# Two-layer relational graph convolution with residual and layer normalisation

A Trainium2 kernel in raw Bass, and a series of changes to it. Each change is traced through the code, then its result is given.

The kernel cuts the 80000 sorted edges into 625 tiles of 128; per tile the Pool engine gathers source rows into a 13-slot ring, the vector engine builds a one-hot of destination and edge type in one of four slots, the tensor engine multiplies the two into PSUM, and the vector engine adds the product into `sums`. Each layer runs this as 12 trips of 52 tiles plus one final tile, with indices and keys copied 13 columns at a time into the two-buffer `src_now` and `key_now`. As node tiles of 125 become complete, the scalar engine packs their sums and the tensor engine applies the relation weights between edge multiplies. The first layer's rows go to `hidden` in DRAM; the second layer adds `x` and is normalised by the Pool, scalar and vector engines. Counting semaphores such as `staged`, `keyed`, `landed`, `hot`, `multiplied` and `added` order everything.

## The reference

~~~python
import numpy as np
import jax
import jax.numpy as jnp
def _softmax(x, axis=-1):
    return jax.nn.softmax(x, axis=axis)
def _gelu(x):
    return jax.nn.gelu(x, approximate=True)
def _silu(x):
    return jax.nn.silu(x)
def _sigmoid(x):
    return jax.nn.sigmoid(x)
def _layernorm(x, axis=-1, eps=1e-05):
    m = jnp.mean(x, axis=axis, keepdims=True)
    v = jnp.var(x, axis=axis, keepdims=True)
    return (x - m) / jnp.sqrt(v + eps)
def _scatter_add(tgt, idx, src, axis=0):
    return tgt.at[idx].add(src)
def _segment_sum(src, seg, n):
    return jax.ops.segment_sum(src, seg, n)
kernel_name = 'mk_gnn_resnorm_d1_gnn_r8_d672a9'
def setup_inputs(seed: int=0):
    np.random.seed(seed)
    _w = jnp.asarray
    def _rec_inputs():
        import jax
        import jax.numpy as jnp
        _gk = jax.random.key(seed)
        x = -8.776e-05 + 1 * jax.random.normal(jax.random.fold_in(_gk, 1), (2500, 256), jnp.float32)
        src = jax.random.randint(jax.random.fold_in(_gk, 2), (80000,), 0, 2500, jnp.int32)
        dst = jnp.minimum((2500 * jax.random.uniform(jax.random.fold_in(_gk, 3), (80000,)) ** 2.0).astype(jnp.int32), 19999)
        _o = jnp.argsort(dst, stable=True)
        src = src[_o]
        dst = dst[_o]
        edge_type_8 = jax.random.randint(jax.random.fold_in(_gk, 12), (80000,), 0, 8, jnp.int32)
        return (x, src, dst, edge_type_8)
    x, src, dst, edge_type_8 = _rec_inputs()
    def _L0_gnn_setup():
        import jax, jax.numpy as jnp
        import numpy as np
        N_NODES = 2500
        N_EDGES = 40000
        D = 256
        R = 8
        def _xavier(key, shape):
            fan_in, fan_out = (shape[-2], shape[-1])
            bound = float(np.sqrt(6.0 / (fan_in + fan_out)))
            return jax.random.uniform(key, shape, jnp.float32, -bound, bound)
        def _rgcn_layer(x, W, self_w, b, src, dst, edge_type, num_nodes):
            xW = jnp.einsum('ni,rio->rno', x, W)
            msg = xW[edge_type, src]
            agg = jax.ops.segment_sum(msg, dst, num_segments=num_nodes)
            return agg + x @ self_w + b
        key = jax.random.key(seed)
        ks = jax.random.split(key, 10)
        x = jax.random.normal(ks[0], (N_NODES, D), jnp.float32)
        edge_index = jax.random.randint(ks[1], (2, N_EDGES), 0, N_NODES)
        edge_type = jax.random.randint(ks[2], (N_EDGES,), 0, R)
        W1 = _xavier(ks[3], (R, D, D))
        self_w1 = _xavier(ks[4], (D, D))
        b1 = jnp.zeros((D,), jnp.float32)
        W2 = _xavier(ks[5], (R, D, D))
        self_w2 = _xavier(ks[6], (D, D))
        b2 = jnp.zeros((D,), jnp.float32)
        return {'x': x, 'W1': W1, 'self_w1': self_w1, 'b1': b1, 'W2': W2, 'self_w2': self_w2, 'b2': b2, 'edge_index': edge_index, 'edge_type': edge_type}
    _L0_gnn_all = _L0_gnn_setup()
    _L0_gnn_in = {k: v for k, v in _L0_gnn_all.items() if k in ('W1', 'self_w1', 'b1', 'W2', 'self_w2', 'b2')}
    del _L0_gnn_all
    return {'x': x, 'src': src, 'dst': dst, 'edge_type_8': edge_type_8, 'L0_gnn_W1': _L0_gnn_in['W1'], 'L0_gnn_self_w1': _L0_gnn_in['self_w1'], 'L0_gnn_b1': _L0_gnn_in['b1'], 'L0_gnn_W2': _L0_gnn_in['W2'], 'L0_gnn_self_w2': _L0_gnn_in['self_w2'], 'L0_gnn_b2': _L0_gnn_in['b2']}
def reference(x, src, dst, edge_type_8, L0_gnn_W1, L0_gnn_self_w1, L0_gnn_b1, L0_gnn_W2, L0_gnn_self_w2, L0_gnn_b2):
    import jax
    import jax.numpy as jnp
    def _L0_gnn_ref(x, W1, self_w1, b1, W2, self_w2, b2, edge_index, edge_type):
        import jax, jax.numpy as jnp
        import numpy as np
        N_NODES = 2500
        N_EDGES = 40000
        D = 256
        R = 8
        def _xavier(key, shape):
            fan_in, fan_out = (shape[-2], shape[-1])
            bound = float(np.sqrt(6.0 / (fan_in + fan_out)))
            return jax.random.uniform(key, shape, jnp.float32, -bound, bound)
        def _rgcn_layer(x, W, self_w, b, src, dst, edge_type, num_nodes):
            xW = jnp.einsum('ni,rio->rno', x, W)
            msg = xW[edge_type, src]
            agg = jax.ops.segment_sum(msg, dst, num_segments=num_nodes)
            return agg + x @ self_w + b
        src, dst = (edge_index[0], edge_index[1])
        h = _rgcn_layer(x, W1, self_w1, b1, src, dst, edge_type, N_NODES)
        h = jax.nn.relu(h)
        out = _rgcn_layer(h, W2, self_w2, b2, src, dst, edge_type, N_NODES)
        return out
    edge_index = jnp.stack([src, dst])
    x = _layernorm(x + _L0_gnn_ref(x, L0_gnn_W1, L0_gnn_self_w1, L0_gnn_b1, L0_gnn_W2, L0_gnn_self_w2, L0_gnn_b2, edge_index, edge_type_8), axis=-1)
    return x
_drawn_inputs = setup_inputs
def setup_inputs(seed=0):
    import zlib
    import numpy as np
    out = dict(_drawn_inputs(seed))
    spreads = {'L0_gnn_b1': (0.0, 0.37), 'L0_gnn_b2': (0.0, 0.8)}
    factors = {}
    for name, (base, spread) in spreads.items():
        noise = np.random.default_rng([zlib.crc32(name.encode()), seed]).standard_normal(out[name].shape)
        drawn = base * np.exp(spread * noise) if base else spread * noise
        out[name] = jnp.asarray(drawn.astype(out[name].dtype))
    for name, factor in factors.items():
        out[name] = (out[name] * factor).astype(out[name].dtype)
    return out
~~~

## The kernel

This version passes the check below.

~~~python
from contextlib import ExitStack
import concourse.bass as bass
from concourse import mybir
F32 = mybir.dt.float32
I32 = mybir.dt.int32
U32 = mybir.dt.uint32
ALU = mybir.AluOpType
ACT = mybir.ActivationFunctionType
AX = mybir.AxisListType
def gnn_resnorm(nc, x, src, dst, edge_type, w1, self_w1, b1, w2, self_w2, b2, out):
    N, D = x.shape
    E = src.shape[0]
    R = w1.shape[0]
    P = 128
    HALVES = D // P
    TILES = E // P
    SPAN = 12
    COLS = SPAN * R
    NODES = 125
    NT = N // NODES
    NC = NODES * R
    LP = 125
    LT = TILES // LP
    RING = 13
    BODY = 4 * RING
    LOOPS = TILES // BODY
    REST = TILES - LOOPS * BODY
    STAGINGS = LOOPS * BODY // RING + 2
    LISTED = STAGINGS * RING
    LOAD = 16
    OH = 4
    AHEAD = 2
    HOTS = LOOPS * BODY + AHEAD
    PIECES = 6
    EPS = 1e-5
    ACC = (N + SPAN) * R
    assert HALVES == 2 and TILES * P == E and NT * NODES == N and LP * LT == TILES
    assert REST == 1 and COLS <= P and RING // 2 == PIECES
    with ExitStack() as ctx:
        def sb(name, shape, dt):
            return ctx.enter_context(nc.sbuf_tensor(name, shape, dt))
        def ps(name, shape, dt=F32):
            return ctx.enter_context(nc.psum_tensor(name, shape, dt))
        def sem(name):
            return ctx.enter_context(nc.semaphore(name))
        sums = sb("sums", [P, HALVES, ACC], F32)
        weights = sb("weights", [P, R + 1, HALVES, D], F32)
        rows = sb("rows", [P, RING, D], F32)
        onehot = sb("onehot", [P, OH, COLS], F32)
        packed = sb("packed", [P, HALVES, R, NODES], F32)
        own = sb("own", [NODES, D], F32)
        own_t = sb("own_t", [P, HALVES, NODES], F32)
        result = sb("result", [NODES, D], F32)
        src_col = sb("src_col", [P, LISTED], mybir.dt.uint16)
        key_col = sb("key_col", [P, LISTED], mybir.dt.uint16)
        src_now = sb("src_now", [P, 2, RING], U32)
        key_now = sb("key_now", [P, 2, RING], F32)
        ident = sb("ident", [P, P], F32)
        single = sb("single", [33, TILES + 7], F32)
        offset_row = single[0:1, :].bitcast(I32)
        bias = single[32:33, 0:D]
        ones = single[32:33, D:D + P]
        zero = sb("zero", [P, 1], F32)
        scalars_row = sb("scalars_row", [1, 32], I32)
        shift = sb("shift", [P, 1], F32)
        row_sum = sb("row_sum", [NODES, NT], F32)
        neg_mean = sb("neg_mean", [NODES, NT], F32)
        square_sum = sb("square_sum", [NODES, NT], F32)
        spread = sb("spread", [NODES, NT], F32)
        eps = sb("eps", [NODES, 1], F32)
        one = sb("one", [NODES, 1], F32)
        prep = weights.rearrange("p a b c -> p (a b c)")
        L = LT * P
        dst_list, src_list, typ_list = (prep[0:LP, i * L:(i + 1) * L].bitcast(I32) for i in range(3))
        src_f, key_f = (prep[0:LP, i * L:(i + 1) * L] for i in range(3, 5))
        tile_no = prep[0:NT, 5 * L:5 * L + TILES]
        offsets_nt = prep[0:NT, 5 * L + TILES:5 * L + 2 * TILES].bitcast(I32)
        at = 5 * L + 2 * TILES
        least, most, width = (prep[0:LP, at + i * LT:at + (i + 1) * LT] for i in range(3))
        offset_f = prep[0:LP, at + 3 * LT:at + 4 * LT].bitcast(I32)
        widest = prep[0:LP, at + 4 * LT:at + 4 * LT + 1]
        limit = prep[0:NT, at + 4 * LT + 1:at + 4 * LT + 2]
        last_f = prep[0:NT, at + 4 * LT + 2:at + 4 * LT + 3]
        banks = [ps(f"bank{i}", [P, 512]) for i in range(OH + 4)]
        product = [banks[i][:, 0:HALVES * COLS].rearrange("p (h c) -> p h c", h=HALVES) for i in range(OH)]
        ps_out = banks[OH][0:NODES, 0:D]
        ps_own = banks[OH + 1][:, 0:HALVES * NODES].rearrange("p (h c) -> p h c", h=HALVES)
        ps_iota = banks[OH + 2][:, 0:COLS]
        ps_widest = banks[OH + 3][0:1, 0:LP]
        ps_last = banks[OH][0:1, 0:NT]
        hidden = nc.dram_tensor("hidden", (N, D), F32).ap()
        offset_dram = nc.dram_tensor("offset_dram", (1, TILES), I32).ap()
        s_dst = sem("s_dst")
        s_src = sem("s_src")
        s_typ = sem("s_typ")
        s_const = sem("s_const")
        s_zero = sem("s_zero")
        s_eps = sem("s_eps")
        s_iota = sem("s_iota")
        s_iota_ps = sem("s_iota_ps")
        s_ends = sem("s_ends")
        s_block = sem("s_block")
        s_stats = sem("s_stats")
        s_offset = sem("s_offset")
        s_off_st = sem("s_off_st")
        s_off_ld = sem("s_off_ld")
        s_widest = sem("s_widest")
        s_widest_t = sem("s_widest_t")
        s_width = sem("s_width")
        s_list_f = sem("s_list_f")
        s_turned = sem("s_turned")
        s_tables = sem("s_tables")
        s_limits = sem("s_limits")
        s_reach = sem("s_reach")
        s_last_f = sem("s_last_f")
        s_last_t = sem("s_last_t")
        s_last_row = sem("s_last_row")
        staged = sem("staged")
        keyed = sem("keyed")
        landed = [sem(f"landed{j}") for j in range(RING)]
        hot = sem("hot")
        multiplied = sem("multiplied")
        added = sem("added")
        weights_in = sem("weights_in")
        own_in = sem("own_in")
        residual_in = sem("residual_in")
        own_turned = sem("own_turned")
        own_t_ready = sem("own_t_ready")
        packed_ready = sem("packed_ready")
        cleared = sem("cleared")
        cleared_pool = sem("cleared_pool")
        cleared_dve = sem("cleared_dve")
        cleared_dma = sem("cleared_dma")
        transformed = sem("transformed")
        result_ready = sem("result_ready")
        hidden_out = sem("hidden_out")
        stat = sem("stat")
        x_staged = sem("x_staged")
        x_landed = sem("x_landed")
        x_hot = sem("x_hot")
        x_multiplied = sem("x_multiplied")
        x_dve = sem("x_dve")
        x_over = sem("x_over")
        s_sd = sem("s_sd")
        s_rstd_p = sem("s_rstd_p")
        s_rstd_v = sem("s_rstd_v")
        s_norm_p = sem("s_norm_p")
        s_norm_a = sem("s_norm_a")
        s_norm_v = sem("s_norm_v")
        s_out = sem("s_out")
        block = ctx.enter_context(nc.Block())
        LAST, WIDTH = 0, NT
        BY_POOL = 9
        EARLY = NT - 2
        CLEAR_BLOCK = 1700
        COPIES = 5
        CLEAR_DMA = (COPIES + 1) * CLEAR_BLOCK
        CLEAR_POOL = 15000
        M0, A0 = RING, OH
        F0 = 1
        def rows_before(layer, j):
            return layer * (LOOPS * BODY // RING + (1 if j < REST else 0)) * 16
        @block.sync
        def _(sp):
            sp.nop().then_inc(hidden_out, 16 * F0)
            sp.dma_start(src_list, src.rearrange("(p e) -> p e", p=LP)).then_inc(s_src, 16)
            sp.dma_start(dst_list, dst.rearrange("(p e) -> p e", p=LP)).then_inc(s_dst, 16)
            sp.dma_start(typ_list, edge_type.rearrange("(p e) -> p e", p=LP)).then_inc(s_typ, 16)
            sp.wait_ge(s_block, 1)
            def copy_block(i):
                at = i * CLEAR_BLOCK
                sp.dma_start(sums[:, 1, at:at + CLEAR_BLOCK], sums[:, 1, 0:CLEAR_BLOCK]).then_inc(cleared_dma, 16)
            copy_block(1)
            sp.wait_ge(s_offset, 1)
            sp.dma_start(offset_dram.rearrange("a (p t) -> (a p) t", p=LP), offset_f).then_inc(s_off_st, 16)
            copy_block(2)
            sp.wait_ge(s_off_st, 16)
            sp.dma_start(offset_row[:, 0:TILES], offset_dram).then_inc(s_off_ld, 16)
            sp.dma_start(offsets_nt, offset_dram.broadcast_to((NT, TILES))).then_inc(s_off_ld, 16)
            for i in range(3, COPIES + 1):
                copy_block(i)
            for layer, (w, sw, b, table) in enumerate(((w1, self_w1, b1, x), (w2, self_w2, b2, hidden))):
                if layer == 0:
                    sp.wait_ge(s_tables, 2 * LT)
                    sp.wait_ge(s_last_row, 1)
                else:
                    sp.wait_ge(transformed, F0 + layer * NT)
                for r in range(R):
                    sp.dma_start(weights[:, r, :, :], w[r].rearrange("(h p) o -> p h o", p=P)).then_inc(weights_in, 16)
                sp.dma_start(weights[:, R, :, :], sw.rearrange("(h p) o -> p h o", p=P)).then_inc(weights_in, 16)
                sp.dma_start(bias[:, :], b.rearrange("(a o) -> a o", a=1)).then_inc(weights_in, 16)
                if layer:
                    sp.wait_ge(hidden_out, 16 * (F0 + NT))
                def load(n):
                    sp.wait_ge(own_turned, n + (F0 + layer * NT))
                    sp.dma_start(own[:, :], table[bass.ds(n * NODES, NODES), :]).then_inc(own_in, 16)
                    if layer == 1:
                        sp.wait_ge(transformed, n + (F0 + NT))
                        sp.dma_start(result[:, :], x[bass.ds(n * NODES, NODES), :]).then_inc(residual_in, 16)
                def store(n):
                    if layer == 0:
                        sp.wait_ge(result_ready, n + (F0 + 1))
                        sp.dma_start(hidden[bass.ds(n * NODES, NODES), :], result[:, :]).then_inc(hidden_out, 16)
                load(0)
                with sp.Fori(0, NT - 1) as n:
                    load(n + 1)
                    store(n)
                store(NT - 1)
            normal = sums[:, 0, 0:N * R].rearrange("p (n c) -> p n c", n=NT)[:, :, 0:D]
            out_v = out.rearrange("(n p) d -> p n d", p=NODES)
            cut = NODES // 16 * 16
            for done, count, a, z in ((s_norm_p, BY_POOL, 0, BY_POOL), (s_norm_a, EARLY - BY_POOL, BY_POOL, EARLY),
                                      (s_norm_v, 1, EARLY, EARLY + 1), (s_norm_v, 2, EARLY + 1, NT)):
                sp.wait_ge(done, count)
                sp.dma_start(out_v[0:cut, a:z, :], normal[0:cut, a:z, :]).then_inc(s_out, 16)
                sp.dma_start(out_v[cut:NODES, a:z, :], normal[cut:NODES, a:z, :]).then_inc(s_out, 16)
            sp.wait_ge(s_out, 8 * 16)
        @block.gpsimd
        def _(pool):
            pool.memset(ident[:, :], 0.0).then_inc(s_const, 1)
            pool.wait_ge(s_const, 1)
            pool.affine_select(out=ident[:, :], in_=ident[:, :], compare_op=ALU.not_equal, fill=1.0,
                               base=0, pattern=[[-1, P]], channel_multiplier=1).then_inc(s_const, 1)
            pool.iota(onehot[:, 0, :], [[1, COLS]], base=0, channel_multiplier=0,
                      allow_small_or_imprecise_dtypes=True).then_inc(s_iota, 1)
            pool.iota(tile_no, [[1, TILES]], base=1, channel_multiplier=0,
                      allow_small_or_imprecise_dtypes=True).then_inc(s_limits, 1)
            pool.iota(limit, [[1, 1]], base=NC, channel_multiplier=NC,
                      allow_small_or_imprecise_dtypes=True).then_inc(s_limits, 1)
            pool.memset(sums[:, 1, CLEAR_DMA:CLEAR_POOL], 0.0).then_inc(cleared_pool, 1)
            def gather(table, buf, index):
                return pool.indirect_dma_start(out=rows[:, buf, :], out_offset=None, in_=table,
                                               in_offset=bass.IndirectOffsetOnAxis(ap=index, axis=0))
            pool.wait_ge(s_width, 1)
            passes = pool.value_load(scalars_row[0:1, WIDTH:WIDTH + 1], min_val=0, max_val=N) // SPAN
            need = pool.alloc_register("need")
            for layer, table in enumerate((x, hidden)):
                if layer:
                    pool.wait_ge(hidden_out, 16 * (F0 + NT))
                with pool.If(passes > 0):
                    with pool.Fori(0, passes):
                        with pool.Fori(0, TILES):
                            pool.wait_ge(x_staged, 1)
                            pool.sem_clear(x_staged)
                            gather(table, 0, src_now[:, 1, 0:1]).then_inc(x_landed, 16)
                    pool.wait_ge(x_over, layer + 1)
                with pool.Fori(0, LOOPS) as c:
                    for j in range(BODY):
                        if j % RING == 0:
                            pool.wait_ge(staged, BODY // RING * c + (layer * STAGINGS + j // RING + 1))
                        pool.reg_mov(need, BODY * c + (M0 + layer * TILES + j - RING + 1))
                        pool.wait_ge(s_width, 1)
                        pool.wait_ge(multiplied, need)
                        gather(table, j % RING, src_now[:, j // RING % 2, j % RING:j % RING + 1]).then_inc(landed[j % RING], 16)
                pool.wait_ge(staged, layer * STAGINGS + LOOPS * BODY // RING + 1)
                pool.wait_ge(multiplied, M0 + layer * TILES + TILES - RING)
                gather(table, 0, src_now[:, 0, 0:1]).then_inc(landed[0], 16)
            pool.wait_ge(s_eps, 2)
            pool.wait_ge(s_sd, 1)
            pool.tensor_tensor(spread[:, 0:EARLY], spread[:, 0:EARLY], one[:, 0:1].broadcast_to((NODES, EARLY)),
                               ALU.pow).then_inc(s_rstd_p, 1)
            pool.wait_ge(s_rstd_p, 1)
            pool.tensor_tensor(row_sum[:, 0:EARLY], neg_mean[:, 0:EARLY], spread[:, 0:EARLY],
                               ALU.mult).then_inc(s_rstd_p, 1)
            for n in range(BY_POOL):
                y = sums[0:NODES, 0, n * NC:n * NC + D]
                pool.tensor_scalar(y, y, neg_mean[:, n:n + 1], spread[:, n:n + 1], ALU.add,
                                   ALU.mult).then_inc(s_norm_p, 1)
        @block.tensor
        def _(pe):
            pe.nop().then_inc(multiplied, M0)
            pe.nop().then_inc(transformed, F0)
            pe.nop().then_inc(own_turned, F0)
            pe.wait_ge(s_const, 2)
            for k, lst in enumerate((src_f, key_f)):
                pe.wait_ge(s_list_f, k + 1)
                for i in range(LT):
                    g = LT * k + i
                    if g >= OH:
                        pe.wait_ge(s_tables, g - OH + 1)
                    pe.transpose(banks[g % OH][:, 0:LP], lst[:, i * P:(i + 1) * P],
                                 ident[0:LP, 0:LP]).then_inc(s_turned, 1)
                    if g == OH - 1:
                        pe.wait_ge(s_widest, 1)
                        pe.transpose(ps_widest, widest, ident[0:LP, 0:LP]).then_inc(s_widest_t, 1)
            pe.wait_ge(s_last_f, 1)
            pe.transpose(ps_last, last_f, ident[0:NT, 0:NT]).then_inc(s_last_t, 1)
            pe.wait_ge(s_width, 1)
            passes = pe.value_load(scalars_row[0:1, WIDTH:WIDTH + 1], min_val=0, max_val=N) // SPAN
            pe.wait_ge(s_last_row, 1)
            CUTS = [0, 0, 4, 8, 12, 14, 16]
            node = pe.alloc_register("node")
            last = pe.alloc_register("last")
            gathered = pe.alloc_register("gathered")
            pe.reg_mov(gathered, 0)
            def begin(layer, n):
                if layer == 0:
                    pe.wait_ge(weights_in, 16 * (R + 2))
                else:
                    pe.wait_ge(weights_in, 32 * (R + 2))
                pe.wait_ge(own_in, 16 * n + 16 * (layer * NT + 1))
                for h in range(HALVES):
                    mm = pe.transpose(ps_own[:, h, :], own[:, h * P:(h + 1) * P], ident[0:NODES, 0:NODES])
                mm.then_inc(own_turned, 1)
                pe.wait_ge(result_ready, n + (F0 + layer * NT))
                pe.matmul(ps_out[:, :], ones[:, 0:NODES], bias[:, :], start=True, stop=False)
            def add_residual(n):
                pe.wait_ge(residual_in, 16 * n + 16)
                pe.matmul(ps_out[:, :], ident[0:NODES, 0:NODES], result[:, :], start=False, stop=False)
            def add_own(layer, n, last_product):
                pe.wait_ge(own_t_ready, n + (layer * NT + 1))
                for h in range(HALVES):
                    mm = pe.matmul(ps_out[:, :], own_t[:, h, :], weights[:, R, h, :], start=False,
                                   stop=last_product and h == HALVES - 1)
                return mm
            parts = [(h, r) for h in range(HALVES) for r in range(R)]
            def piece(layer, k):
                n = pe.snap(node, min_val=0, max_val=NT - 1)
                if k == 0:
                    begin(layer, n)
                    if layer:
                        add_residual(n)
                for h, r in parts[CUTS[k]:CUTS[k + 1]]:
                    if r == 0:
                        pe.wait_ge(packed_ready, 2 * n + (2 * layer * (NT - 1) + h + 1))
                    pe.matmul(ps_out[:, :], packed[:, h, r, :], weights[:, r, h, :], start=False, stop=False)
                if k == PIECES - 1:
                    add_own(layer, n, True).then_inc(transformed, 1)
            def multiply(buf, oh, hot_need, landed_need, added_need):
                pe.wait_ge(hot, hot_need)
                pe.wait_ge(landed[buf], landed_need)
                pe.wait_ge(added, added_need)
                for h in range(HALVES):
                    mm = pe.matmul(product[oh][:, h, :], rows[:, buf, h * P:(h + 1) * P], onehot[:, oh, :],
                                   start=True, stop=True)
                mm.then_inc(multiplied, 1)
            for layer in range(2):
                with pe.If(passes > 0):
                    with pe.Fori(0, passes):
                        with pe.Fori(0, TILES):
                            pe.wait_ge(x_hot, 1)
                            pe.sem_clear(x_hot)
                            pe.reg_add(gathered, gathered, 16)
                            pe.wait_ge(x_landed, pe.snap(gathered, min_val=16))
                            for h in range(HALVES):
                                mm = pe.matmul(product[0][:, h, :], rows[:, 0, h * P:(h + 1) * P],
                                               onehot[:, 0, :], start=True, stop=True)
                            mm.then_inc(x_multiplied, 1)
                pe.reg_mov(node, 0)
                pe.reg_load(last, scalars_row[0:1, LAST:LAST + 1])
                with pe.Fori(0, LOOPS) as c:
                    for j in range(BODY):
                        t0 = layer * TILES + j
                        multiply(j % RING, j % OH,
                                 BODY * c + (layer * HOTS + j + 1),
                                 16 * BODY // RING * c + (rows_before(layer, j % RING) + 16 * (j // RING + 1)),
                                 BODY * c + (A0 + t0 + 1 - OH))
                        if j % RING % 2 == 0 and j % RING < 2 * PIECES:
                            q, k = j // RING, (j % RING) // 2
                            done = BODY * c + RING * q
                            with pe.If(pe.snap(last, min_val=0, max_val=TILES) <= done):
                                piece(layer, k)
                                if k == PIECES - 1:
                                    pe.reg_add(node, node, 1)
                                    pe.reg_load(last, scalars_row[0:1, bass.ds(pe.snap(node, min_val=0, max_val=NT - 1), 1)])
                with pe.If(pe.snap(node, min_val=0, max_val=NT - 1) >= NT - 1):
                    begin(layer, NT - 1)
                multiply(0, (LOOPS * BODY) % OH, layer * HOTS + TILES,
                         rows_before(layer + 1, 0), A0 + (layer + 1) * TILES - OH)
                first = pe.snap(node, min_val=0, max_val=NT - 1)
                with pe.If(first < NT - 1):
                    with pe.Fori(first, NT - 1) as m:
                        pe.reg_mov(node, m)
                        for k in range(PIECES):
                            piece(layer, k)
                    begin(layer, NT - 1)
                add_own(layer, NT - 1, False)
                if layer:
                    add_residual(NT - 1)
                pe.wait_ge(added, A0 + (layer + 1) * TILES)
                for h, r in parts:
                    mm = pe.matmul(ps_out[:, :], sums[:, h, (NT - 1) * NC:NT * NC].rearrange("p (m r) -> p r m", r=R)[:, r, :],
                                   weights[:, r, h, :], start=False, stop=(h, r) == parts[-1])
                mm.then_inc(transformed, 1)
        @block.scalar
        def _(act):
            act.nop().then_inc(result_ready, F0)
            act.wait_ge(s_zero, 1)
            act.activation(sums[:, 0, :], zero[:, 0:1].broadcast_to((P, ACC)), ACT.Copy).then_inc(cleared, 1)
            need = act.alloc_register("need")
            def pack(layer, n):
                final = act.value_load(scalars_row[0:1, bass.ds(n, 1)], min_val=0, max_val=TILES)
                act.reg_mov(need, final + (A0 + layer * TILES))
                act.wait_ge(s_zero, 1)
                act.wait_ge(added, need)
                for h in range(HALVES):
                    act.activation(packed[:, h, :, :],
                                   sums[:, h, bass.ds(n * NC, NC)].rearrange("p (m r) -> p r m", r=R),
                                   ACT.Copy).then_inc(packed_ready, 1)
            def copy_own(layer, n):
                act.wait_ge(own_turned, n + (F0 + layer * NT + 1))
                act.activation(own_t[:, :, :], ps_own[:, :, :], ACT.Copy).then_inc(own_t_ready, 1)
            def clear(n):
                act.activation(sums[:, :, bass.ds(n * NC, NC)],
                               zero[:, None, 0:1].broadcast_to((P, HALVES, NC)), ACT.Copy).then_inc(cleared, 1)
            def finish(layer, n):
                act.reg_mov(need, n + (F0 + layer * NT + 1))
                act.wait_ge(s_zero, 1)
                act.wait_ge(transformed, need)
                if layer == 0:
                    act.wait_ge(hidden_out, 16 * n + 16 * F0)
                    act.activation(result[:, :], ps_out[:, :], ACT.Relu).then_inc(result_ready, 1)
                else:
                    act.activation(sums[0:NODES, 0, bass.ds(n * NC, D)], ps_out[:, :], ACT.Identity,
                                   accum_out=row_sum[:, bass.ds(n, 1)]).then_inc(stat, 1)
                    act.reg_mov(need, 2 * n + 1)
                    act.wait_ge(s_zero, 1)
                    act.wait_ge(stat, need)
                    act.activation(neg_mean[:, bass.ds(n, 1)], row_sum[:, bass.ds(n, 1)], ACT.Copy,
                                   scale=-1.0 / D).then_inc(stat, 1)
                    act.reg_mov(need, 2 * n + 2)
                    act.wait_ge(s_zero, 1)
                    act.wait_ge(stat, need)
                    act.activation(ps_out[:, :], ps_out[:, :], ACT.Square, bias=neg_mean[:, bass.ds(n, 1)],
                                   accum_out=square_sum[:, bass.ds(n, 1)]).then_inc(result_ready, 1)
            act.wait_ge(s_last_row, 1)
            with act.Fori(0, NT - 1) as n:
                pack(0, n)
                copy_own(0, n)
                act.reg_mov(need, 2 * n + 2)
                act.wait_ge(s_zero, 1)
                act.wait_ge(packed_ready, need)
                clear(n)
                finish(0, n)
            copy_own(0, NT - 1)
            finish(0, NT - 1)
            clear(NT - 1)
            with act.Fori(0, EARLY) as n:
                pack(1, n)
                copy_own(1, n)
                finish(1, n)
            pack(1, EARLY)
            copy_own(1, EARLY)
            def deviation(a, z):
                act.wait_ge(result_ready, F0 + NT + z)
                act.activation(spread[:, a:z], square_sum[:, a:z], ACT.Sqrt, bias=eps[:, 0:1],
                               scale=1.0 / D).then_inc(s_sd, 1)
            act.wait_ge(s_eps, 1)
            deviation(0, EARLY)
            act.wait_ge(s_rstd_p, 2)
            for n in range(BY_POOL, EARLY):
                y = sums[0:NODES, 0, n * NC:n * NC + D]
                act.activation(y, y, ACT.Identity, bias=row_sum[:, n:n + 1],
                               scale=spread[:, n:n + 1]).then_inc(s_norm_a, 1)
            finish(1, EARLY)
            copy_own(1, NT - 1)
            deviation(EARLY, NT - 1)
            finish(1, NT - 1)
            deviation(NT - 1, NT)
        @block.vector
        def _(dve):
            dve.memset(zero[:, :], 0.0).then_inc(s_zero, 1)
            dve.memset(ones[:, :], 1.0).then_inc(added, A0)
            dve.memset(src_col[:, TILES:LISTED], 0).then_inc(s_ends, 1)
            dve.memset(key_col[:, TILES:LISTED], 0).then_inc(s_ends, 1)
            dve.memset(eps[:, :], EPS).then_inc(s_eps, 1)
            dve.memset(one[:, :], -1.0).then_inc(s_eps, 1)
            dve.memset(sums[:, 1, 0:CLEAR_BLOCK], 0.0).then_inc(s_block, 1)
            dve.wait_ge(s_src, 16)
            dve.tensor_copy(src_f, src_list).then_inc(s_list_f, 1)
            dve.wait_ge(s_dst, 16)
            lists = dst_list.rearrange("p (t e) -> p t e", t=LT)
            dve.tensor_reduce(least, lists, AX.X, ALU.min).then_inc(s_stats, 1)
            dve.tensor_reduce(most, lists, AX.X, ALU.max).then_inc(s_stats, 1)
            dve.wait_ge(s_stats, 2)
            dve.tensor_tensor(width, most, least, ALU.subtract).then_inc(s_stats, 1)
            dve.tensor_scalar(offset_f, least, float(R), None, ALU.mult).then_inc(s_offset, 1)
            dve.wait_ge(s_stats, 3)
            dve.tensor_reduce(widest, width, AX.X, ALU.max).then_inc(s_widest, 1)
            def tabulate(k, table):
                cols = table[:, 0:TILES].rearrange("p (q i) -> p i q", i=LT)
                for i in range(LT):
                    g = LT * k + i
                    dve.wait_ge(s_turned, g + 1)
                    dve.tensor_copy(cols[:, i, :], banks[g % OH][:, 0:LP]).then_inc(s_tables, 1)
            def stage(table, now, buf, column):
                return dve.tensor_copy(now[:, buf, :], table[:, bass.ds(column, RING)])
            tabulate(0, src_col)
            dve.wait_ge(s_widest_t, 1)
            dve.tensor_reduce(scalars_row[0:1, WIDTH:WIDTH + 1], ps_widest, AX.X, ALU.max).then_inc(s_width, 1)
            dve.wait_ge(s_tables, LT)
            dve.wait_ge(s_ends, 2)
            stage(src_col, src_now, 0, 0).then_inc(staged, 1)
            for i in range(LT):
                e = slice(i * P, (i + 1) * P)
                op = dve.tensor_scalar(key_f[:, e], dst_list[:, e], least[:, i:i + 1], float(R), ALU.subtract, ALU.mult)
            op.then_inc(s_stats, 1)
            dve.wait_ge(s_typ, 16)
            dve.wait_ge(s_stats, 4)
            dve.tensor_tensor(key_f, key_f, typ_list, ALU.add).then_inc(s_list_f, 1)
            dve.wait_ge(s_iota, 1)
            dve.tensor_copy(ps_iota[:, :], onehot[:, 0, :]).then_inc(s_iota_ps, 1)
            tabulate(1, key_col)
            dve.memset(sums[:, 1, CLEAR_POOL:ACC], 0.0).then_inc(cleared_dve, 1)
            dve.wait_ge(s_off_ld, 32)
            dve.wait_ge(s_limits, 2)
            dve.scalar_tensor_tensor(out=tile_no, in0=offsets_nt, scalar=limit, in1=tile_no,
                                     op0=ALU.is_lt, op1=ALU.mult).then_inc(s_reach, 1)
            dve.wait_ge(s_reach, 1)
            dve.tensor_reduce(last_f, tile_no, AX.X, ALU.max).then_inc(s_last_f, 1)
            dve.wait_ge(s_last_t, 1)
            dve.tensor_copy(scalars_row[0:1, LAST:LAST + NT], ps_last).then_inc(s_last_row, 1)
            dve.wait_ge(s_tables, 2 * LT)
            dve.wait_ge(s_iota_ps, 1)
            dve.wait_ge(s_width, 1)
            passes = dve.value_load(scalars_row[0:1, WIDTH:WIDTH + 1], min_val=0, max_val=N) // SPAN
            def make_onehot(oh, key):
                return dve.tensor_scalar(onehot[:, oh, :], ps_iota[:, :], key, None, ALU.is_equal)
            def add(product_buf, offset):
                part = sums[:, :, bass.ds(offset, COLS)]
                return dve.tensor_tensor(part, part, product[product_buf][:, :, :], ALU.add)
            def wait_clear(layer):
                if layer == 0:
                    dve.wait_ge(cleared, 1)
                    dve.wait_ge(cleared_pool, 1)
                    dve.wait_ge(cleared_dma, 16 * COPIES)
                    dve.wait_ge(cleared_dve, 1)
                    dve.wait_ge(s_block, 1)
                else:
                    dve.wait_ge(cleared, 1 + NT)
            at = dve.alloc_register("at")
            offs = [dve.alloc_register(f"offset{j}") for j in range(LOAD)]
            for layer in range(2):
                T0 = layer * TILES
                if layer:
                    dve.wait_ge(staged, layer * STAGINGS)
                    dve.wait_ge(keyed, layer * STAGINGS)
                    stage(src_col, src_now, 0, 0).then_inc(staged, 1)
                with dve.If(passes > 0):
                    wait_clear(layer)
                    dve.memset(shift[:, :], 0.0).then_inc(x_dve, 1)
                    dve.wait_ge(x_dve, 1)
                    dve.sem_clear(x_dve)
                    with dve.Fori(0, passes) as p:
                        dve.tensor_scalar(shift[:, :], shift[:, :], float(COLS), None, ALU.add).then_inc(x_dve, 1)
                        dve.wait_ge(x_dve, 1)
                        dve.sem_clear(x_dve)
                        with dve.Fori(0, TILES) as t:
                            dve.tensor_copy(src_now[:, 1, 0:1], src_col[:, bass.ds(t, 1)]).then_inc(x_staged, 1)
                            dve.tensor_copy(key_now[:, 1, 0:1], key_col[:, bass.ds(t, 1)]).then_inc(x_dve, 1)
                            dve.wait_ge(x_dve, 1)
                            dve.sem_clear(x_dve)
                            dve.tensor_scalar(onehot[:, 0, :], ps_iota[:, :], shift[:, 0:1], key_now[:, 1, 0:1],
                                              ALU.add, ALU.is_equal).then_inc(x_hot, 1)
                            base = dve.value_load(offset_row[0:1, bass.ds(t, 1)], min_val=0, max_val=N * R)
                            dve.reg_alu(at, dve.to_reg(base + (p + 1) * COLS), N * R, ALU.min)
                            dve.wait_ge(x_multiplied, 1)
                            dve.sem_clear(x_multiplied)
                            add(0, dve.snap(at, min_val=0, max_val=N * R)).then_inc(x_dve, 1)
                            dve.wait_ge(x_dve, 1)
                            dve.sem_clear(x_dve)
                    dve.nop().then_inc(x_over, 1)
                stage(key_col, key_now, 0, 0).then_inc(keyed, 1)
                stage(src_col, src_now, 1, RING).then_inc(staged, 1)
                stage(key_col, key_now, 1, RING).then_inc(keyed, 1)
                dve.wait_ge(keyed, layer * STAGINGS + 1)
                for t in range(AHEAD):
                    dve.wait_ge(multiplied, M0 + T0 - OH + t + 1)
                    make_onehot(t, key_now[:, 0, t:t + 1]).then_inc(hot, 1)
                wait_clear(layer)
                with dve.Fori(0, LOOPS) as c:
                    for j in range(BODY):
                        i = j + AHEAD
                        g = i // RING
                        if i % RING == 0:
                            dve.wait_ge(keyed, BODY // RING * c + (layer * STAGINGS + g + 1))
                        dve.wait_ge(multiplied, BODY * c + (M0 + T0 + i - OH + 1))
                        make_onehot(i % OH, key_now[:, g % 2, i % RING:i % RING + 1]).then_inc(hot, 1)
                        if j % LOAD == 0:
                            some = min(LOAD, BODY - j)
                            dve.reg_load(offs[:some], offset_row[0:1, bass.ds(c * BODY + j, some)])
                        dve.wait_ge(multiplied, BODY * c + (M0 + T0 + j + 1))
                        dve.wait_ge(added, BODY * c + (A0 + T0 + j))
                        add(j % OH, dve.snap(offs[j % LOAD], min_val=0, max_val=N * R)).then_inc(added, 1)
                        if j % RING == RING - 1:
                            buf = j // RING % 2
                            stage(src_col, src_now, buf, c * BODY + j + 1 + RING).then_inc(staged, 1)
                            stage(key_col, key_now, buf, c * BODY + j + 1 + RING).then_inc(keyed, 1)
                last_offset = dve.value_load(offset_row[0:1, TILES - 1:TILES], min_val=0, max_val=N * R)
                dve.wait_ge(multiplied, M0 + T0 + TILES)
                dve.wait_ge(added, A0 + T0 + TILES - 1)
                add((TILES - 1) % OH, last_offset).then_inc(added, 1)
            for g, n in enumerate(range(EARLY, NT)):
                dve.wait_ge(s_sd, g + 2)
                dve.reciprocal(spread[:, n:n + 1], spread[:, n:n + 1]).then_inc(s_rstd_v, 1)
                dve.wait_ge(s_rstd_v, g + 1)
                y = sums[0:NODES, 0, n * NC:n * NC + D]
                dve.tensor_scalar(y, y, neg_mean[:, n:n + 1], spread[:, n:n + 1], ALU.add,
                                  ALU.mult).then_inc(s_norm_v, 1)
_INS = ['x', 'src', 'dst', 'edge_type_8', 'L0_gnn_W1', 'L0_gnn_self_w1', 'L0_gnn_b1', 'L0_gnn_W2', 'L0_gnn_self_w2', 'L0_gnn_b2']
def kernel(**inputs):
    import numpy as _np
    import concourse.bacc as _bacc
    from concourse import mybir as _mybir
    from concourse.bass_utils import run_bass_kernel_spmd as _run
    nc = _bacc.Bacc("TRN2", target_bir_lowering=False, num_devices=1)
    arrays, args = {}, []
    for name in _INS:
        a = _np.ascontiguousarray(inputs[name])
        arrays[f"in_{name}_dram"] = a
        args.append(nc.dram_tensor(f"in_{name}_dram", a.shape, _mybir.dt.from_np(a.dtype), kind="ExternalInput").ap())
    args.append(nc.dram_tensor("out_dram", tuple(inputs['x'].shape), _mybir.dt.float32, kind="ExternalOutput").ap())
    gnn_resnorm(nc, *args)
    r = _run(nc, [arrays], core_ids=[0])
    return r.results[0]["out_dram"]
~~~

## The check

Each version is built for the chip and then run in the instruction-level simulator with its race detector on. The run must end, and the outputs must be finite and agree with the reference within bounds. A version can fail by a data race (a PSUM bank conflict among them), a semaphore race, a deadlock, NaN or inf, wrong values, a read of memory that it has not written, or a refusal by the build. The simulator fills memory that was never written with NaN and refuses most reads of bytes that still belong to an earlier tile.

## Change 1, to the kernel above

~~~diff
--- before.py
+++ after.py
@@ -533,8 +533,6 @@
             for layer in range(2):
                 T0 = layer * TILES
                 if layer:
-                    dve.wait_ge(staged, layer * STAGINGS)
-                    dve.wait_ge(keyed, layer * STAGINGS)
                     stage(src_col, src_now, 0, 0).then_inc(staged, 1)
                 with dve.If(passes > 0):
                     wait_clear(layer)
~~~

The vector engine no longer waits on `staged` and `keyed` for all of the first layer's stagings before it stages the second layer's first entries. Two things are to be checked: whether the last first-layer stagings into `src_now` and `key_now` are ordered before the second layer rewrites those buffers, and whether the gathers' `staged` thresholds still identify the staging whose indices they read.

Each layer issues two stagings ahead of its loop and 4 × 12 = 48 inside it, which is `STAGINGS` = 50. The last one, at `j` = 51 of the twelfth trip, writes buffer 51 // 13 % 2 = 1 and raises `staged` to 50. Afterwards the vector engine waits for `multiplied` 638, which reaches back through the final gather to `staged` 49, and for `added` 628, the add just before that last staging. Buffer 0 is covered. With `passes` at 0, no wait covering the fiftieth staging precedes `stage(src_col, src_now, 1, RING)`, which rewrites buffer 1. The last `key_now` staging is exposed the same way one line later.

The counts are unchanged, so `staged` 51 is still the second layer's first staging and the gathers' thresholds hold.

Two unsynchronised writes thus meet in buffer 1 of `src_now`. The Trainium skill's "VectorE: DVE Perf Modes" says the drain is no data-visibility fence. Four Vector instructions lie between the writes, so it is the check's ordering rule that is broken, not bytes shown to go wrong on a chip.

Verdict: it fails with a data race.

Result: the version failed with a data race.

~~~text
RaceCondition: Single-core race (core 0)
WRITE(src_now) without proper synchronization with prior op WRITE(src_now) which is DVE instruction #1384, but this WRITE is only synchronized with DVE instructions through #1383.
Prior Instruction I-4170 : DVE TensorCopy out=[dt.uint32@src_now_set+13:[[26, 128], [1, 13]]] in=[dt.uint16@src_col_set:R[DVE_tmp_4173][[650, 128], [1, 13]]]  update:S[staged]++1
Current Instruction I-4266 : DVE TensorCopy out=[dt.uint32@src_now_set+13:[[26, 128], [1, 13]]] in=[dt.uint16@src_col_set+13:[[650, 128], [1, 13]]]  update:S[staged]++1
~~~

## Change 2, to the kernel above

~~~diff
--- before.py
+++ after.py
@@ -352,7 +352,7 @@
                     for j in range(BODY):
                         t0 = layer * TILES + j
                         multiply(j % RING, j % OH,
-                                 BODY * c + (layer * HOTS + j + 1),
+                                 BODY * c + (t0 + 1),
                                  16 * BODY // RING * c + (rows_before(layer, j % RING) + 16 * (j // RING + 1)),
                                  BODY * c + (A0 + t0 + 1 - OH))
                         if j % RING % 2 == 0 and j % RING < 2 * PIECES:
@@ -365,7 +365,7 @@
                                     pe.reg_load(last, scalars_row[0:1, bass.ds(pe.snap(node, min_val=0, max_val=NT - 1), 1)])
                 with pe.If(pe.snap(node, min_val=0, max_val=NT - 1) >= NT - 1):
                     begin(layer, NT - 1)
-                multiply(0, (LOOPS * BODY) % OH, layer * HOTS + TILES,
+                multiply(0, (LOOPS * BODY) % OH, (layer + 1) * TILES,
                          rows_before(layer + 1, 0), A0 + (layer + 1) * TILES - OH)
                 first = pe.snap(node, min_val=0, max_val=NT - 1)
                 with pe.If(first < NT - 1):
@@ -564,18 +564,16 @@
                 stage(src_col, src_now, 1, RING).then_inc(staged, 1)
                 stage(key_col, key_now, 1, RING).then_inc(keyed, 1)
                 dve.wait_ge(keyed, layer * STAGINGS + 1)
-                for t in range(AHEAD):
-                    dve.wait_ge(multiplied, M0 + T0 - OH + t + 1)
-                    make_onehot(t, key_now[:, 0, t:t + 1]).then_inc(hot, 1)
+                dve.wait_ge(multiplied, M0 + T0 - OH + 1)
+                make_onehot(0, key_now[:, 0, 0:1]).then_inc(hot, 1)
                 wait_clear(layer)
                 with dve.Fori(0, LOOPS) as c:
                     for j in range(BODY):
-                        i = j + AHEAD
-                        g = i // RING
-                        if i % RING == 0:
+                        g = (j + 1) // RING
+                        if (j + 1) % RING == 0:
                             dve.wait_ge(keyed, BODY // RING * c + (layer * STAGINGS + g + 1))
-                        dve.wait_ge(multiplied, BODY * c + (M0 + T0 + i - OH + 1))
-                        make_onehot(i % OH, key_now[:, g % 2, i % RING:i % RING + 1]).then_inc(hot, 1)
+                        dve.wait_ge(multiplied, BODY * c + (M0 + T0 + j + 2 - OH))
+                        make_onehot((j + 1) % OH, key_now[:, g % 2, (j + 1) % RING:(j + 1) % RING + 1]).then_inc(hot, 1)
                         if j % LOAD == 0:
                             some = min(LOAD, BODY - j)
                             dve.reg_load(offs[:some], offset_row[0:1, bass.ds(c * BODY + j, some)])
~~~

One-hot production runs one tile ahead of the adds instead of two, and the tensor engine's `hot` thresholds count `TILES` per layer instead of `HOTS`. Two things are to be checked: whether `hot` reaches each threshold exactly when that tile's one-hot is written, in both layers, and whether the `multiplied` waits keep each `onehot` slot, slot 0 at the layer change included, from being overwritten before its matmul.

The prologue raises `hot` once, for tile 0, and the loop raises it 624 times, for tiles 1 to 624, so a layer gives 625 = `TILES`. In trip `c`, step `j` writes the one-hot of tile 52c + j + 1 as increment 52c + j + 2 of its layer. The tensor engine asks `BODY * c + (t0 + 1)` for tile 52c + j, which is that tile's own increment. The final `multiply` asks 625 and then 1250, the increments of tile 624. The second layer's tile 0 asks 626, its own prologue.

Tile i goes to slot i % 4, and its write waits for `multiplied` at 13 + T0 + i - 3, which is reached when tile i - 4, the slot's previous reader, is done. At the layer change slot 0 was last read by tile 624, while the prologue's own wait asks only 635. The vector engine has already passed `dve.wait_ge(multiplied, M0 + T0 + TILES)`, 638, which includes that matmul and the last readers of slots 1 to 3. Tile 12's key read precedes the rewrite of its `key_now` buffer, because step 12 waits for tile 12's multiply.

Verdict: it passes the check.

Result: the version passed the check.

## Change 3, on top of change 2

~~~diff
--- before.py
+++ after.py
@@ -29,8 +29,6 @@
     LISTED = STAGINGS * RING
     LOAD = 16
     OH = 4
-    AHEAD = 2
-    HOTS = LOOPS * BODY + AHEAD
     PIECES = 6
     EPS = 1e-5
     ACC = (N + SPAN) * R
@@ -252,7 +250,7 @@
                         pool.wait_ge(s_width, 1)
                         pool.wait_ge(multiplied, need)
                         gather(table, j % RING, src_now[:, j // RING % 2, j % RING:j % RING + 1]).then_inc(landed[j % RING], 16)
-                pool.wait_ge(staged, layer * STAGINGS + LOOPS * BODY // RING + 1)
+                pool.wait_ge(staged, (layer + 1) * STAGINGS)
                 pool.wait_ge(multiplied, M0 + layer * TILES + TILES - RING)
                 gather(table, 0, src_now[:, 0, 0:1]).then_inc(landed[0], 16)
             pool.wait_ge(s_eps, 2)
@@ -533,8 +531,6 @@
             for layer in range(2):
                 T0 = layer * TILES
                 if layer:
-                    dve.wait_ge(staged, layer * STAGINGS)
-                    dve.wait_ge(keyed, layer * STAGINGS)
                     stage(src_col, src_now, 0, 0).then_inc(staged, 1)
                 with dve.If(passes > 0):
                     wait_clear(layer)
~~~

Unused constants go, the Pool engine's final gather of each layer waits for all of that layer's stagings, and the vector engine's `staged` and `keyed` waits before the second layer are dropped. Two things are to be checked: whether the last `key_now` staging is ordered before the second layer rewrites that buffer, and whether the new `staged` wait orders the last `src_now` staging before its rewrite.

The last `key_now` staging of the first layer, at `j` = 51 of the twelfth trip, writes buffer 1 and raises `keyed` to 50. The last `keyed` wait in that layer is at the same step, with 4 × 11 + 4 + 1 = 49. The next is `layer * STAGINGS + 1` = 51, below `stage(key_col, key_now, 1, RING)`. With `passes` at 0, the waits between lead back no further than the `src_now` staging that precedes the `key_now` one. Nothing orders the fiftieth key staging before buffer 1 is rewritten.

For `src_now` the chain closes. The final gather waits for `staged` 50, its landing releases the final `multiply`, and the vector engine waits for `multiplied` 638 before leaving the layer. The last `src_now` staging is complete before the rewrite.

The break is therefore in `key_now` alone. By the Trainium skill's "VectorE: DVE Perf Modes", the vector engine's drain is not a visibility fence. Four Vector instructions separate the writes, so the detector's rule is what is broken, rather than bytes shown to be wrong on a chip.

Verdict: it fails with a data race.

Result: the version failed with a data race.

~~~text
RaceCondition: Single-core race (core 0)
WRITE(key_now) without proper synchronization with prior op WRITE(key_now) which is DVE instruction #1384, but this WRITE is only synchronized with DVE instructions through #1383.
Prior Instruction I-4171 : DVE TensorCopy out=[dt.float32@key_now_set+13:[[26, 128], [1, 13]]] in=[dt.uint16@key_col_set:R[DVE_tmp_4172][[650, 128], [1, 13]]]  update:S[keyed]++1
Current Instruction I-4263 : DVE TensorCopy out=[dt.float32@key_now_set+13:[[26, 128], [1, 13]]] in=[dt.uint16@key_col_set+13:[[650, 128], [1, 13]]]  update:S[keyed]++1
~~~

## Change 4, to the kernel above

~~~diff
--- before.py
+++ after.py
@@ -352,7 +352,7 @@
                     for j in range(BODY):
                         t0 = layer * TILES + j
                         multiply(j % RING, j % OH,
-                                 BODY * c + (layer * HOTS + j + 1),
+                                 BODY * c + (t0 + 1),
                                  16 * BODY // RING * c + (rows_before(layer, j % RING) + 16 * (j // RING + 1)),
                                  BODY * c + (A0 + t0 + 1 - OH))
                         if j % RING % 2 == 0 and j % RING < 2 * PIECES:
~~~

The `hot` threshold of the tensor engine's main loop becomes `BODY * c + (t0 + 1)`, counting `TILES` per earlier layer instead of `HOTS`. Two things are to be checked: whether in the second layer each threshold is reached only after that tile's `onehot` slot is written, and whether the loop's thresholds agree with the `hot` increments per layer and with the unchanged final `multiply`.

The vector engine raises `hot` 626 times per layer: two one-hots in the prologue and 624 in the loop, the last being for tile 625, which is never multiplied. In the second layer `t0` = 625 + `j`, so tile 0 asks for `hot` 626. That count is reached by the first layer's surplus one-hot, in slot 1. The one-hot of the second layer's tile 0, in slot 0, is increment 627.

The remaining waits of that `multiply` are looser. `landed[0]` comes from a gather that needs `staged` 51, the second layer's first index staging, which is issued before any of that layer's one-hots. `added` asks 626, reached by an add of the first layer. So slot 0 may be read while it still holds tile 624's one-hot.

In the first layer `t0` = `j` and nothing moves. The unchanged final `multiply` asks 626 + 625 = 1251, which matches the increments, so loop and final line disagree by one. The second layer's first matmul reads `onehot` unsynchronised, and on a chip it could use stale data.

Verdict: it fails with a data race.

Result: the version failed with a data race.

~~~text
RaceCondition: Single-core race (core 0)
READ(onehot) without proper synchronization with prior op WRITE(onehot) which is DVE instruction #1391, but this READ is only synchronized with DVE instructions through #1387.
Prior Instruction I-4270 : DVE TensorScalarPtr wait:S[multiplied]>=635 out=[dt.float32@onehot_set:[[384, 128], [1, 96]]] in=[dt.float32@bank6_set:[[512, 128], [1, 96]], dt.float32@key_now_set:[[26, 128], [1, 1]]] op0=AluOpType.is_equal reverse0=False op1=AluOpType.bypass reverse1=False apply_transpose=False is_tensor_scalar_addr=False is_scalar_tensor_tensor=False is_tensor_tensor_scan=False negate_second_output=False  update:S[hot]++1
[cut]
~~~

## Change 5, on top of change 2

~~~diff
--- before.py
+++ after.py
@@ -564,8 +564,9 @@
                 stage(src_col, src_now, 1, RING).then_inc(staged, 1)
                 stage(key_col, key_now, 1, RING).then_inc(keyed, 1)
                 dve.wait_ge(keyed, layer * STAGINGS + 1)
-                dve.wait_ge(multiplied, M0 + T0 - OH + 1)
-                make_onehot(0, key_now[:, 0, 0:1]).then_inc(hot, 1)
+                for t in range(AHEAD):
+                    dve.wait_ge(multiplied, M0 + T0 - OH + t + 1)
+                    make_onehot(t, key_now[:, 0, t:t + 1]).then_inc(hot, 1)
                 wait_clear(layer)
                 with dve.Fori(0, LOOPS) as c:
                     for j in range(BODY):
~~~

The prologue again makes `AHEAD` one-hots before the main loop, while the loop keeps making the one-hot of tile `j + 1`. Two things are to be checked: whether each `hot` threshold on the tensor engine is reached only after that tile's one-hot is written, and whether no `onehot` slot, slot 1 at the loop's start included, is rewritten while a matmul may read it.

The prologue raises `hot` to 1 for tile 0 and to 2 for tile 1. Step `j` = 0 of the loop then makes tile 1 again and raises `hot` to 3; tile 2 comes at `j` = 1 as increment 4. The tensor engine asks 2 for tile 1, which the first copy already satisfies, and 3 for tile 2, which the second copy of tile 1 satisfies. From tile 2 on, each threshold of the first layer is one short.

Slot 1 is written by the prologue behind `multiplied` 11, and again at `j` = 0 behind 13 + 2 - 4 = 11. `pe.nop().then_inc(multiplied, M0)` gives 13 at the start, so neither wait needs any matmul. No wait on `hot` or on tile 1's multiply stands between the two writes, and tile 1's matmul may be reading the slot as well.

The unsynchronised rewrite of `onehot` slot 1 comes first, because tile 2's early read needs `hot` 3, which only that rewrite supplies. The rewritten bytes are the same, but the early read of slot 2 could take wrong data on a chip.

Verdict: it fails with a data race.

Result: the version failed with a data race.

~~~text
RaceCondition: Single-core race (core 0)
WRITE(onehot) without proper synchronization with prior op WRITE(onehot) which is DVE instruction #41, but this WRITE is only synchronized with DVE instructions through #37.
Prior Instruction I-3401 : DVE TensorScalarPtr wait:S[multiplied]>=11 out=[dt.float32@onehot_set+96:[[384, 128], [1, 96]]] in=[dt.float32@bank6_set:[[512, 128], [1, 96]], dt.float32@key_now_set+1:[[26, 128], [1, 1]]] op0=AluOpType.is_equal reverse0=False op1=AluOpType.bypass reverse1=False apply_transpose=False is_tensor_scalar_addr=False is_scalar_tensor_tensor=False is_tensor_tensor_scan=False negate_second_output=False  update:S[hot]++1
[cut]
~~~

## Change 6, on top of change 2

~~~diff
--- before.py
+++ after.py
@@ -29,8 +29,6 @@
     LISTED = STAGINGS * RING
     LOAD = 16
     OH = 4
-    AHEAD = 2
-    HOTS = LOOPS * BODY + AHEAD
     PIECES = 6
     EPS = 1e-5
     ACC = (N + SPAN) * R
@@ -252,7 +250,7 @@
                         pool.wait_ge(s_width, 1)
                         pool.wait_ge(multiplied, need)
                         gather(table, j % RING, src_now[:, j // RING % 2, j % RING:j % RING + 1]).then_inc(landed[j % RING], 16)
-                pool.wait_ge(staged, layer * STAGINGS + LOOPS * BODY // RING + 1)
+                pool.wait_ge(staged, (layer + 1) * STAGINGS)
                 pool.wait_ge(multiplied, M0 + layer * TILES + TILES - RING)
                 gather(table, 0, src_now[:, 0, 0:1]).then_inc(landed[0], 16)
             pool.wait_ge(s_eps, 2)
~~~

The unused constants `AHEAD` and `HOTS` are deleted, and the Pool engine's final gather of each layer waits for `(layer + 1) * STAGINGS` on `staged`, one more than before. Two things are to be checked: whether the vector engine reaches that count without needing the final gather first, and whether `src_now[:, 0, 0:1]` still holds the final tile's indices after the additional staging.

In the version it starts from, the fiftieth staging of a layer is issued at `j` = 51 of the twelfth trip, after the add of tile 623. That add needs the multiply of tile 623, whose row gather is the last one inside the Pool engine's own loop, ahead of the changed wait. The one-hot at that step waits for tile 620's multiply. The vector engine first needs the final tile at `dve.wait_ge(multiplied, M0 + T0 + TILES)`, which is below the loop. So `staged` reaches 50, and 100 in the second layer, without the final gather.

The final tile's indices come from column 11 × 52 + 38 + 1 + 13 = 624, staged at `j` = 38 into buffer 0. The additional staging at `j` = 51 has 51 // 13 = 3, so it writes buffer 1. Buffer 0 is next rewritten at the second layer's start, behind `multiplied` 638, which includes the matmul that consumed the gathered rows.

`AHEAD` and `HOTS` have no use left: the thresholds count `TILES`, and the prologue names slot 0.

Verdict: it passes the check.

Result: the version passed the check.

## Change 7, to the kernel above

~~~diff
--- before.py
+++ after.py
@@ -564,9 +564,8 @@
                 stage(src_col, src_now, 1, RING).then_inc(staged, 1)
                 stage(key_col, key_now, 1, RING).then_inc(keyed, 1)
                 dve.wait_ge(keyed, layer * STAGINGS + 1)
-                for t in range(AHEAD):
-                    dve.wait_ge(multiplied, M0 + T0 - OH + t + 1)
-                    make_onehot(t, key_now[:, 0, t:t + 1]).then_inc(hot, 1)
+                dve.wait_ge(multiplied, M0 + T0 - OH + 1)
+                make_onehot(0, key_now[:, 0, 0:1]).then_inc(hot, 1)
                 wait_clear(layer)
                 with dve.Fori(0, LOOPS) as c:
                     for j in range(BODY):
~~~

The prologue makes only tile 0's one-hot, while the main loop still makes the one-hot of tile `j + AHEAD` and the tensor engine keeps its `hot` thresholds. Two things are to be checked: whether every tile's one-hot, tile 1 included, is written before its matmul, and whether the `hot` increments per layer suffice for all thresholds built on `HOTS`.

The prologue now writes slot 0 for tile 0, and the loop's first step has `i` = 0 + `AHEAD` = 2, so it writes slot 2. No line makes the one-hot of tile 1. Slot 1 is first written at `j` = 3, for tile 5, behind `multiplied` 13 + 5 - 3 = 15, a count that tile 1's own multiply must supply. `pool.iota(onehot[:, 0, :], ...)` fills slot 0 only. The tensor engine asks `hot` 2 for tile 1; tile 0 and tile 2 provide those two increments. The matmul then reads `onehot` slot 1, which nothing has written.

A layer now gives 1 + 624 = 625 increments, 1250 over both, while thresholds use `HOTS` = 626 per layer. The second layer's final `multiply` asks 626 + 625 = 1251, which never comes, so it would hang there.

That second fault lies at the end of the second layer. The uninitialised read happens on the second tile of the first layer, so it is met first.

Verdict: it reads memory that it has not written, or goes out of bounds.

Result: the version read memory that it had not written, or went out of bounds.

~~~text
RuntimeError: Attempt to read data for sbuf tensor onehot (id: 9) accessed memory that's uninitialized
~~~

## Change 8, on top of change 6

~~~diff
--- before.py
+++ after.py
@@ -250,7 +250,7 @@
                         pool.wait_ge(s_width, 1)
                         pool.wait_ge(multiplied, need)
                         gather(table, j % RING, src_now[:, j // RING % 2, j % RING:j % RING + 1]).then_inc(landed[j % RING], 16)
-                pool.wait_ge(staged, (layer + 1) * STAGINGS)
+                pool.wait_ge(staged, layer * STAGINGS + LOOPS * BODY // RING + 1)
                 pool.wait_ge(multiplied, M0 + layer * TILES + TILES - RING)
                 gather(table, 0, src_now[:, 0, 0:1]).then_inc(landed[0], 16)
             pool.wait_ge(s_eps, 2)
~~~

The Pool engine's wait before the final gather of each layer goes back to `layer * STAGINGS + LOOPS * BODY // RING + 1` on `staged`, one staging fewer. Two things are to be checked: whether that count covers the staging that writes the indices in `src_now[:, 0, 0:1]`, and whether the layer's last staging is ordered before the second layer rewrites `src_now`.

The restored threshold is 48 + 1 = 49 in the first layer and 99 in the second. A layer stages twice before the loop and four times per trip, so eleven trips give 46. In the twelfth trip `j` = 12, 25 and 38 bring 47, 48 and 49. The forty-ninth copies from column 11 × 52 + 38 + 1 + 13 = 624 into buffer 38 // 13 % 2 = 0. Its first column holds the final tile's indices, and these are what the gather reads from `src_now[:, 0, 0:1]`.

The fiftieth staging, at `j` = 51, writes buffer 1, and the gather no longer waits for it. The vector engine itself does: in the version it starts from, `dve.wait_ge(staged, layer * STAGINGS)` asks 50 before the second layer's first staging, and the `keyed` wait beside it asks 50 for `key_now`. Both buffers' last writes are therefore complete before any rewrite. The gather's own read of buffer 0 precedes the rewrite through `landed[0]` and `multiplied` 638.

Verdict: it passes the check.

Result: the version passed the check.
